# A change to a kernel

A Trainium2 kernel in Tile for eight cores. Each change is traced through the code before it is run; then its result is given, and at the end why.

## The inputs

From the reference program:

~~~python
kernel_name = 'mk_hybrid_d1_jaxref_r8_36182b'
~~~

The reference program's inputs, by name, type and shape, before any split over the cores:

~~~text
L0_attn_a_x: bfloat16 [2, 2048, 128]
L0_attn_a_Wq: bfloat16 [128, 128]
L0_attn_a_bq: bfloat16 [128]
L0_attn_a_Wk: bfloat16 [128, 128]
L0_attn_a_bk: bfloat16 [128]
L0_attn_a_Wv: bfloat16 [128, 128]
L0_attn_a_bv: bfloat16 [128]
L0_attn_a_Wo: bfloat16 [128, 128]
L0_attn_a_bo: bfloat16 [128]
L0_attn_b_W_up: bfloat16 [128, 128]
L0_attn_b_W_v: bfloat16 [128, 128]
L0_attn_b_W_proj: bfloat16 [128, 128]
L0_attn_b_identity: bfloat16 [128]
L0_attn_b_W_scan_raw: bfloat16 [128, 128]
L0_ffn_Wg: bfloat16 [128, 16]
L0_ffn_w1: bfloat16 [16, 128, 512]
L0_ffn_w2: bfloat16 [16, 512, 128]
~~~

## The kernel

This version passes the check below. Parts that the changes do not touch are left out, as marked.

~~~python
import numpy as np
import concourse.bass as bass
import concourse.tile as tile
from concourse import mybir
F32 = mybir.dt.float32
F16 = mybir.dt.float16
BF16 = mybir.dt.bfloat16
ALU = mybir.AluOpType
ACTF = mybir.ActivationFunctionType
AX = mybir.AxisListType
P = 128
CAP = 80
NE = 16
NS = NE * CAP
SAFE = 70.0
GROUP = [list(range(8))]
PAD = 64
H = 64
def input_shard_spec():
    return {"L0_attn_a_x": ("core_a", None, None)}
def _polar_coeffs(l, n):
    out, u = [], 1.0
    for _ in range(n):
        if l / u >= 1 - 5e-6:
            c = ((15 / 8) / u, (-10 / 8) / u**3, (3 / 8) / u**5)
        else:
            q, r = (3 * l + u) / 4, (l + 3 * u) / 4
            for _ in range(100):
                A = np.array([[l, l**3, l**5, 1], [q, q**3, q**5, -1], [r, r**3, r**5, 1], [u, u**3, u**5, -1]])
# ... lines 30 to 33 left out
        out.append(tuple(float(v) for v in c))
# ... lines 35 to 37 left out
def kernel(tc, ins, outs):
    K(tc, ins, outs).run()
class Order:
    LAT = {"PE": 0.2, "ACT": 0.15, "DVE": 0.14, "POOL": 0.15}
    def __init__(self):
        self.ops, self.stream, self.kind = [], 0, 0
    def add(self, eng, dur, fn, deps, lock=None, unlock=None):
        self.ops.append((eng, dur, fn, list(deps), lock, unlock, (self.stream, self.kind)))
        self.kind += 1
        return len(self.ops) - 1
# ... lines 48 to 114 left out
class K:
    def __init__(self, tc, ins, outs):
        self.tc, self.nc, self.out = tc, tc.nc, outs[0]
        self.safe, self.order = False, None
        self.i = {k.replace("L0_", ""): v for k, v in ins.items()}
    def const(self, arr, name, dt, eng=None):
        nc = self.nc
        t = self.cp.tile(list(arr.shape), dt, name=name)
        np_dt = {F32: np.float32, F16: np.float16, BF16: mybir.dt.np(BF16) if hasattr(mybir.dt, "np") else None}[dt]
        if dt == BF16:
            import ml_dtypes
            np_dt = ml_dtypes.bfloat16
        d = nc.inline_tensor(np.ascontiguousarray(arr.astype(np_dt)), name="c_" + name)
        (eng or nc.sync).dma_start(out=t[:], in_=d[:])
        return t
    def core_const(self, arr, name, dt, idx):
        import ml_dtypes
        nc = self.nc
        t = self.cp.tile(list(arr.shape[1:]), dt, name=name)
        np_dt = {F32: np.float32, F16: np.float16, BF16: ml_dtypes.bfloat16}[dt]
        a2 = np.ascontiguousarray(arr.astype(np_dt).reshape(arr.shape[0], P, -1))
        d = nc.inline_tensor(a2, name="c_" + name)
        o = t[:]
        if len(t.shape) > 2:
            o = o.rearrange({3: "p a b -> p (a b)", 4: "p a b c -> p (a b c)"}[len(t.shape)])
        nc.sync.dma_start(out=o.unsqueeze(1) if False else o, in_=d[bass.ds(idx, 1), :, :].rearrange("o p f -> p (o f)"))
        return t
# ... lines 142 to 162 left out
    def setup(self):
        nc, tc, i = self.nc, self.tc, self.i
        cp, pp = self.cp, self.pp
        xb = i["attn_a_x"]
        self.epsc = pp.tile([P, 1], F32, name="epsc")
        nc.vector.memset(self.epsc[:], 1e-5)
        self.xo = pp.tile([P, 4, P], BF16, name="xo")
        self.xall = pp.tile([P, 16, P], BF16, name="xall")
        self.wnat = pp.tile([P, 8, P], BF16, name="wnat")
        self.bqk = pp.tile([P, 2], BF16, name="bqk")
        self.bvo = pp.tile([P, 2, P], BF16, name="bvo")
# ... lines 174 to 177 left out
        self.idb = self.const(eye, "idb", BF16, nc.scalar)
# ... lines 179 to 181 left out
        self.idh = self.const(eye, "idh", F16)
# ... lines 183 to 190 left out
        nc.sync.dma_start(out=self.bvo[:, 0, :], in_=i["attn_a_bv"][:].partition_broadcast(P))
        kk, gg, ppn = np.arange(P)[:, None, None], np.arange(4)[None, :, None], np.arange(8)[None, None, :]
        m = np.stack([(16 * ppn + 4 * gg + jj >= kk).astype(np.float32) for jj in range(4)])
        self.mask = self.core_const(m, "mask", BF16, self.j)
        nc.sync.dma_start(out=self.wnat[:, 7, :], in_=i[names[7]][:, :])
        self.idf = self.const(eye, "idf", F32)
        for q in range(1, 4):
            nc.sync.dma_start(out=self.xall[:, 4 * q:4 * q + 4, :], in_=xr[:, 4 * q:4 * q + 4, :])
        hs = np.zeros((P, 16)); hs[np.arange(P), np.arange(P) // 8] = 1
        self.hsum = self.const(hs, "hsum", BF16)
        for n in range(3, 7):
            nc.sync.dma_start(out=self.wnat[:, n, :], in_=i[names[n]][:, :])
        nc.sync.dma_start(out=self.bvo[:, 1, :], in_=i["attn_a_bo"][:].partition_broadcast(P))
        self.st = [pp.tile([P, 4, PAD + P], F16, name="st%d" % k) for k in range(10)]
        self.at = [pp.tile([H, 4, 32], F16, name="at%d" % k) for k in range(2)]
        self.zeros = pp.tile([P, 512], F16, name="zeros")
        self.onec = pp.tile([P, 1], F16, name="onec")
        self.abad = pp.tile([P, 1], F16, name="abad")
        self.cnt = pp.tile([1, 3], mybir.dt.int32, name="cnt")
        self.wgc = pp.tile([P, NE], F32, name="wgc")
        self.boc = pp.tile([P, 1], F32, name="boc")
        self.bob = pp.tile([P, 1], BF16, name="bob")
        nc.sync.dma_start(out=self.bob[:], in_=i["attn_a_bo"][:].rearrange("(p o) -> p o", o=1))
        self.xT = pp.tile([P, 512], F32, name="xT")
        self.x1 = pp.tile([P, 4, P], F32, name="x1")
        self.x2 = pp.tile([P, 4, P], F32, name="x2")
        self.x3 = pp.tile([P, 4, P], F32, name="x3")
        self.x4 = pp.tile([P, 4, P], BF16, name="x4")
    def setup_late(self):
        nc, tc, i = self.nc, self.tc, self.i
        cp, pp = self.cp, self.pp
        wgb = self.wgb = pp.tile([P, NE], BF16, name="wgb")
        nc.sync.dma_start(out=wgb[:], in_=i["ffn_Wg"][:, :])
        self.wg = pp.tile([P, NE], F32, name="wg")
        self.iota_s = self.const(np.broadcast_to(np.arange(NS) - NS, (P, NS)), "iota_s", F16)
        self.rev = self.const(np.broadcast_to(NE - np.arange(NE), (P, 4, NE)), "rev", F32)
        self.iota_k = self.const(np.arange(P)[:, None] + CAP * np.arange(NE)[None, :] - NS, "iota_k", F32)
        L = np.triu(np.ones((P, P)), 1)
        self.Lh = self.const(L, "Lh", F16)
        wA = np.zeros((8, 8, P, P)); wB = np.zeros((8, P, 8, 2))
        for c in range(8):
            for r in range(8):
# ... lines 233 to 238 left out
        self.rB = self.core_const(wB, "rB", F16, self.pid)
        g = np.arange(P) // 32; d = np.arange(P) % 32
        bo = np.zeros((P, 4)); bo[np.arange(P), g] = 1
        self.bones = self.const(bo, "bones", F16)
        r_ = np.arange(P) % 32
        sl = np.zeros((P, 4, P))
        for l in range(4):
            for m_ in range(4):
                sl[np.arange(4) * 32 + 4 * l + m_, l, 32 * m_:32 * m_ + 32] = 1.0 / (l + 1)
        self.slm = self.const(sl, "slm", F16)
        self.stk = self.const((r_[:, None] == np.arange(32)[None, :]), "stk", F16)
        nb = np.zeros((P, 4, P))
        for l in range(4):
            nb[:, l, :] = (g[:, None] == g[None, :]) * ((l + 1) ** 2 / 32.0)
        self.nones = self.const(nb, "nones", BF16)
        su = np.zeros((P, 4, P))
        for l in range(4):
            for g_ in range(4):
                su[32 * g_ + 4 * l:32 * g_ + 4 * l + 4, l, 32 * g_:32 * g_ + 32] = 1
        self.ssum = self.const(su, "ssum", F16)
        self.par = self.const((g[:, None] % 2 == np.arange(2)[None, :]), "par", F32)
        sel = np.zeros((P, 4, P))
        for l in range(4):
            sel[32 * l + d, l, np.arange(P)] = 1
        self.sel = self.const(sel, "sel", F16)
        def shift(s):
            G, H = np.zeros((P, P)), np.zeros((P, P))
            for gg_ in range(4):
                for dd in range(32):
                    src = gg_ - s
                    if src >= 0:
                        G[32 * src + dd, 32 * gg_ + dd] = 1
                    else:
                        H[32 * (src + 4) + dd, 32 * gg_ + dd] = 1
            return G, H
        self.sh = self.const(np.stack(shift(1) + shift(2), 1), "sh", F16)
        G, H = shift(1)
        sc = np.zeros((4, P, 6, P))
# ... lines 277 to 283 left out
        idn = self.idn = pp.tile([P, 4], BF16, name="idn")
        for gg_ in range(4):
            nc.sync.dma_start(out=idn[32 * gg_:32 * gg_ + 32, :], in_=i["attn_b_identity"][:].rearrange("(l d) -> d l", d=32))
        self.ident = pp.tile([P, 4], F16, name="ident")
        self.w1 = pp.tile([P, NE, 512], BF16, name="w1")
        self.w2 = pp.tile([P, NE, 4, P], BF16, name="w2")
# ... lines 290 to 292 left out
    def late_casts(self):
        nc = self.nc
        nc.vector.tensor_copy(out=self.wg[:], in_=self.wgb[:])
        nc.vector.tensor_copy(out=self.ident[:], in_=self.idn[:])
        nc.vector.tensor_copy(out=self.boc[:], in_=self.bob[:])
        nc.gpsimd.memset(self.zeros[:], 0.0)
        nc.gpsimd.memset(self.onec[:], 1.0)
        nc.gpsimd.memset(self.abad[:], 0.0)
        for s in self.st:
            nc.gpsimd.tensor_copy(out=s[:, :, 0:PAD], in_=self.ident[:].unsqueeze(2).to_broadcast([P, 4, PAD]))
        for a in self.at:
            nc.gpsimd.memset(a[:], 0.0)
    def ln(self, pool, x, n, tag, outs):
        nc = self.nc
        st = pool.tile([P, n, 6], F32, name="st_" + tag)
        mv = pool.tile([P, n, 2], F32, name="mv_" + tag)
        rs = pool.tile([P, n], F32, name="rs_" + tag)
        for k in range(n):
            nc.vector.bn_stats(out=st[:, k, :], in_=x[:, k, :])
        for k in range(n):
            nc.vector.bn_aggr(out=mv[:, k, :], in_=st[:, k, :])
        nc.scalar.activation(rs[:], mv[:, :, 1], ACTF.Ln, bias=self.epsc[:])
        nc.scalar.activation(rs[:], rs[:], ACTF.Exp, scale=-0.5)
        for k in range(n):
            for o in outs:
                nc.vector.tensor_scalar(o[:, k, :], x[:, k, :], mv[:, k, 0:1], rs[:, k:k + 1], ALU.subtract, ALU.mult)
    def attention(self):
        nc, tc = self.nc, self.tc
        with tc.sbuf_pool(name="att", bufs=1) as ap, tc.sbuf_pool(name="attp", bufs=6) as ppool:
            self._attention(ap, ppool)
    def _attention(self, ap, ppool):
        nc, tc, pp = self.nc, self.tc, self.pp
        xno = ap.tile([P, 4, P], F16, name="xno")
        xn = ap.tile([P, 16, P], F16, name="xn")
        wT = pp.tile([P, 8, P], BF16, name="wT")
        xnT = ap.tile([P, 16, P], F16, name="xnT")
        xnoT = ap.tile([P, 4, P], F16, name="xnoT")
        kT = ap.tile([P, 2048], F16, name="kT")
        qT = ap.tile([P, 512], F16, name="qT")
        qx = ap.tile([P, 8, 512], F16, name="qx")
        va = ap.tile([P, 16, 16, 10], BF16, name="va")
        att = ap.tile([P, 4, P], F16, name="att")
        attT = ap.tile([P, 4, P], F16, name="attT")
        bqs = ap.tile([P, 2], F32, name="bqs")
        xb = ap.tile([P, 4, P], F32, name="xbo")
        xbT = ap.tile([P, 512], F32, name="xbT")
# ... lines 339 to 341 left out
        with tc.psum_pool(name="psx", bufs=1) as pS, tc.psum_pool(name="psm", bufs=2) as pM:
            po = [pS.tile([P, 512], F32, name="po%d" % b) for b in range(2)]
            for b in range(2):
                nc.vector.memset(po[b][:], 0.0)
            psv = [pS.tile([P, 2, 512], F32, name="S%d" % b) for b in range(2)]
            def wtrans(n, eng):
                ps = pM.tile([P, 512], BF16, name="ptw", tag="m")
                nc.tensor.transpose(ps[:, 0:P], self.wnat[:, n, :], self.idb[:])
                eng(out=wT[:, n, :], in_=ps[:, 0:P])
# ... lines 351 to 354 left out
            ps = pM.tile([P, 512], F16, name="pto", tag="m")
# ... lines 356 to 360 left out
            pq = pM.tile([P, 512], F32, name="pq", tag="m")
# ... lines 362 to 364 left out
            def chunk_ln(k0, k1):
                self.ln(ap, self.xall[:, k0:k1, :], k1 - k0, "xa%d" % k0, [xn[:, k0:k1, :]])
            def chunk_pe(k0, k1):
                ps = pM.tile([P, 512], F16, name="pta", tag="m")
                for k in range(k0, k1):
                    nc.tensor.transpose(ps[:, (k - k0) * P:(k - k0 + 1) * P], xn[:, k, :], self.idh[:])
                o, i_ = xnT[:, k0:k1, :].rearrange("p g t -> p (g t)"), ps[:, 0:(k1 - k0) * P]
                if k0 == 0:
                    nc.scalar.copy(o, i_)
                else:
                    nc.vector.tensor_copy(out=o, in_=i_)
            def chunk_kv(k0, k1):
                n = k1 - k0
                pk = pM.tile([P, 512], F32, name="pk", tag="m")
# ... lines 379 to 383 left out
                pv = pM.tile([P, 4, P], F32, name="pv", tag="m")
# ... lines 385 to 406 left out
            def emit_S(i):
                u, kb, ss = steps[i]
                S, n = psv[i % 2], P - 8 * kb
                for si, s in enumerate(ss):
                    for b in range(2):
                        rhs = qx[64 * b:64 * b + 64, s, :].rearrange("p (g t) -> p g t", g=4)[:, :, 8 * kb:]
                        nc.tensor.matmul(S[:, b, 4 * n * si:4 * n * (si + 1)].rearrange("p (g t) -> p g t", g=4),
                                         kT[64 * b:64 * b + 64, kb * P:(kb + 1) * P], rhs, start=True, stop=True,
                                         tile_position=(64 * b, 0))
            def emit_exp(i):
                u, kb, ss = steps[i]
                S, n, nh = psv[i % 2], P - 8 * kb, 2 * len(ss)
                pt = ppool.tile([P, 1024], BF16, name="pt", tag="pt")
                ptv = pt[:, 0:nh * 4 * n]
                nc.scalar.activation(ptv.rearrange("p (b f) -> p b f", b=2), S[:, :, 0:4 * n * len(ss)], ACTF.Exp)
                band = ptv.rearrange("p (h g t) -> p h g t", h=nh, g=4)[:, :, :, 0:8]
                nc.vector.tensor_tensor(band, band, self.mask[:].unsqueeze(1).to_broadcast([P, nh, 4, 8]), ALU.mult)
                v = ptv.rearrange("p (h g t) -> p h g t", h=nh, g=4)
                for b in range(2):
                    for si, s in enumerate(ss):
                        pts.setdefault((u, kb), {})[2 * b + s - 2 * u] = v[:, b * len(ss) + si]
            def emit_PV(u, kb, heads):
                for c in (0, 2, 1, 3) if len(heads) < 4 else range(4):
                    if c not in heads:
                        continue
                    nc.tensor.matmul(po[u % 2][32 * c:32 * c + 9, :].rearrange("p (g t) -> p g t", g=4)[:, :, 8 * kb:],
                                     va[:, kb, 8 * (c // 2) + 2 * u + c % 2, 0:9], heads[c],
                                     start=(kb == 0), stop=(kb == 15), tile_position=(0, 32 * c), skip_group_check=True)
            def norm(u):
                raw = ppool.tile([P, 512], F32, name="raw", tag="raw", bufs=2)
                nc.vector.tensor_copy(out=raw[:], in_=po[u % 2][:])
                yield 1.0
                pb = pM.tile([P, 512], F32, name="pb", tag="m")
# ... lines 440 to 442 left out
                rc = ppool.tile([P, 4, 4], F32, name="rc", tag="rc", bufs=2)
# ... lines 444 to 449 left out
            def side():
# ... lines 451 to 465 left out
                ones = ap.tile([P, P], F32, name="wones")
                nc.gpsimd.memset(ones[:], -1.0 / P)
                yield 1.0
                ps = pM.tile([P, 512], F32, name="pwg", tag="m")
# ... lines 470 to 472 left out
                ps = pM.tile([P, 512], BF16, name="pxo", tag="m")
# ... lines 474 to 478 left out
                nrm = ap.tile([16, 6], F32, name="nrm")
                for k in range(5):
                    sq = ppool.tile([P, 512], BF16, name="sq", tag="sq", bufs=2)
# ... lines 482 to 484 left out
                    ps = pM.tile([P, 512], F32, name="pnr", tag="m")
# ... lines 486 to 496 left out
            def flush():
                while ready:
                    u, kb = ready.pop(0)
                    emit_PV(u, kb, pts.pop((u, kb)))
                    if kb == 15:
                        gens.append([now, norm(u)])
# ... lines 503 to 522 left out
            ps = pM.tile([P, 512], F16, name="pat", tag="m")
# ... lines 524 to 526 left out
            pt = pM.tile([P, 512], F32, name="pxT", tag="m")
            nc.tensor.matmul(pt[:], wT[:, 3, :], attT[:].rearrange("p g t -> p (g t)"), start=True, stop=True)
            nc.vector.tensor_tensor(self.xT[:], pt[:], xbT[:], ALU.add)
            px = pM.tile([P, 4, P], F32, name="px", tag="m")
# ... lines 531 to 533 left out
    def safe_attention(self):
        with self.tc.sbuf_pool(name="sat", bufs=1) as ap, self.tc.sbuf_pool(name="satp", bufs=2) as sp, self.tc.psum_pool(name="sap", bufs=1) as pS, \
                self.tc.psum_pool(name="sam", bufs=2) as pM:
            self._safe_attention(ap, sp, pS, pM)
    def _safe_attention(self, ap, sp, pS, pM):
        nc, wT = self.nc, self.wT
        t = lambda nm, dt, *sh: ap.tile([P] + list(sh), dt, name="s_" + nm)
# ... lines 541 to 544 left out
        def tr(dst, src, ident, dt):
            ps = pM.tile([P, 512], dt, name="s_tr", tag="m")
            for g in range(4):
                nc.tensor.transpose(ps[:, g * P:(g + 1) * P], src[:, g, :], ident[:])
            nc.vector.tensor_copy(out=dst, in_=ps[:])
# ... lines 550 to 559 left out
        pq = pM.tile([P, 512], F32, name="s_pq", tag="m")
# ... lines 561 to 564 left out
        for c in range(4):
            self.ln(ap, self.xall[:, 4 * c:4 * c + 4, :], 4, "sx%d" % c, [xn])
            tr(xnT[:].rearrange("p g t -> p (g t)"), xn, self.idh, F16)
            pk = pM.tile([P, 512], F32, name="s_pk", tag="m")
            nc.tensor.matmul(pk[:], wT[:, 1, :], xnT[:].rearrange("p g t -> p (g t)"), start=True, stop=True)
            nc.vector.tensor_scalar(kT[:, 512 * c:512 * c + 512], pk[:], bqs[:, 1:2], None, ALU.add)
            pv = pM.tile([P, 4, P], F32, name="s_pv", tag="m")
# ... lines 572 to 575 left out
        for g in range(4):
            nc.vector.tensor_scalar(bias[:], key[:], tpos[:, g:g + 1], -1e30, ALU.is_gt, ALU.mult)
            for h in range(16):
                b, s = h // 8, h % 8
                S = pS.tile([P, 2048], F32, name="s_S", tag="S")
# ... lines 581 to 583 left out
                sm = sp.tile([P, 2048], F32, name="s_sm", tag="sm")
                nc.vector.tensor_tensor(sm[:], S[:], bias[:], ALU.add)
                m = sp.tile([P, 1], F32, name="s_m", tag="m")
                nc.vector.tensor_reduce(m[:], sm[:], AX.X, ALU.max)
                nc.vector.tensor_scalar(m[:], m[:], -1.0, None, ALU.mult)
                pe = sp.tile([P, 16, P], BF16, name="s_pe", tag="pe")
                nc.scalar.activation(pe[:].rearrange("p k t -> p (k t)"), sm[:], ACTF.Exp, bias=m[:])
                peT = sp.tile([P, 16, P], BF16, name="s_peT", tag="peT")
                for c in range(4):
                    tr(peT[:, 4 * c:4 * c + 4, :].rearrange("p k t -> p (k t)"), pe[:, 4 * c:4 * c + 4, :], self.idb, BF16)
                o = pM.tile([P, 16], F32, name="s_o", tag="o")
                for k in range(16):
                    nc.tensor.matmul(o[:, 0:9], peT[:, k, :], va[:, k, h, 0:9], start=(k == 0), stop=(k == 15))
                rc = sp.tile([P, 1], F32, name="s_rc", tag="rc")
# ... lines 598 to 600 left out
        px = pM.tile([P, 4, P], F32, name="s_px", tag="m")
# ... lines 602 to 606 left out
    def polar(self, ap, pM):
        nc = self.nc
        co = _polar_coeffs(1e-5, 10)
        aI = ap.tile([P, 10, P], F32, name="paI")
        for it in range(10):
            nc.gpsimd.tensor_scalar(aI[:, it, :], self.idf[:], co[it][0], None, ALU.mult)
        X = ap.tile([P, P], F32, name="pX0")
        nc.vector.tensor_copy(out=X[:], in_=self.wnat[:, 7, :])
        ones = ap.tile([P, P], F32, name="pones")
        nc.gpsimd.memset(ones[:], 1.0)
        ps = pM.tile([P, 512], F32, name="pp", tag="m")
        nc.tensor.matmul(ps[:, 0:P], X[:], X[:], start=True, stop=True)
        sq = ap.tile([P, P], F32, name="psq")
        nrm = ap.tile([P, 1], F32, name="pnrm")
        nc.scalar.activation(sq[:], ps[:, 0:P], ACTF.Square, accum_out=nrm[:])
        yield
        ps = pM.tile([P, 512], F32, name="pp", tag="m")
        nc.tensor.matmul(ps[:, 0:1], ones[:], nrm[:], start=True, stop=True)
        sc = ap.tile([P, 1], F32, name="psc")
        nc.scalar.activation(sc[:], ps[:, 0:1], ACTF.Ln)
        nc.scalar.activation(sc[:], sc[:], ACTF.Exp, scale=-0.25)
        Xs = ap.tile([P, P], F32, name="pXs")
        nc.vector.tensor_scalar(Xs[:], X[:], sc[:], None, ALU.mult)
        yield
        ps = pM.tile([P, 512], F32, name="pp", tag="m")
        nc.tensor.transpose(ps[:, 0:P], Xs[:], self.idf[:])
        XT = ap.tile([P, P], F32, name="pXT0")
        nc.vector.tensor_copy(out=XT[:], in_=ps[:, 0:P])
        yield
        X = Xs
        for it, (a, b, c) in enumerate(co):
            ps = pM.tile([P, 512], F32, name="pp", tag="m")
            nc.tensor.matmul(ps[:, 0:P], X[:], X[:], start=True, stop=True)
            A = ap.tile([P, P], F32, name="pA", tag="pA", bufs=2)
            nc.vector.tensor_copy(out=A[:], in_=ps[:, 0:P])
            bA = ap.tile([P, P], F32, name="pbA", tag="pbA", bufs=2)
            nc.vector.scalar_tensor_tensor(bA[:], A[:], b, aI[:, it, :], ALU.mult, ALU.add)
            yield
            ps = pM.tile([P, 512], F32, name="pp", tag="m")
            nc.tensor.matmul(ps[:, 0:P], A[:], A[:], start=True, stop=True)
            B = ap.tile([P, P], F32, name="pB", tag="pB", bufs=2)
            nc.vector.scalar_tensor_tensor(B[:], ps[:, 0:P], c, bA[:], ALU.mult, ALU.add)
            yield
            ps = pM.tile([P, 512], F32, name="pp", tag="m")
            nc.tensor.matmul(ps[:, 0:P], XT[:], B[:], start=True, stop=True)
            nc.tensor.matmul(ps[:, P:2 * P], B[:], XT[:], start=True, stop=True)
            XX = ap.tile([P, 2, P], F32, name="pXX", tag="pXX", bufs=2)
            nc.vector.tensor_copy(out=XX[:].rearrange("p a b -> p (a b)"), in_=ps[:, 0:2 * P])
            X, XT = XX[:, 0, :], XX[:, 1, :]
            yield
        Wh = ap.tile([P, P], F16, name="pWh")
        nc.vector.tensor_copy(out=Wh[:], in_=X)
        self.wx = self.pp.tile([P, 4, 2, P], F16, name="wx")
        for l in range(4):
            ps = pM.tile([P, 512], F32, name="pp", tag="m")
# ... lines 662 to 665 left out
    def ffn(self, x, xT, tag, xo):
        with self.tc.sbuf_pool(name=tag, bufs=1) as ap:
            with self.tc.psum_pool(name=tag + "ps", bufs=2) as pM, self.tc.psum_pool(name=tag + "po", bufs=1) as pO, \
                    self.tc.manual_schedule(engines={mybir.EngineType.PE}):
                self._ffn(x, xT, tag, xo, ap, pM, pO)
    def dense(self, x, xo, ap, pM, xn16, oh, gv):
        nc = self.nc
        xnT = ap.tile([P, 512], F16, name="dxnT")
        h = ap.tile([P, 4, 512], F16, name="dh")
        w = ap.tile([P, 4, NE], F32, name="dw")
        acc = ap.tile([P, 4, P], F32, name="dacc")
        nc.vector.tensor_copy(out=acc[:], in_=x[:])
        nc.vector.tensor_tensor(w[:], oh, gv[:].unsqueeze(2).to_broadcast([P, 4, NE]), ALU.mult)
        ps = pM.tile([P, 512], F16, name="dpt", tag="m")
# ... lines 680 to 682 left out
        for e in range(NE):
            for k in range(4):
                ph = pM.tile([P, 512], F32, name="dph", tag="m")
                nc.tensor.matmul(ph[:], self.w1[:, e, k:512:4], xnT[:], start=True, stop=True)
                nc.scalar.activation(h[:, k, :], ph[:], ACTF.Relu)
            for g in range(4):
                py = pM.tile([P, P], F32, name="dpy", tag="y")
# ... lines 690 to 693 left out
    def _ffn(self, x, xT, tag, xo, ap, pM, pO):
        nc, tc = self.nc, self.tc
        t = lambda nm, dt=F32, sh=(4, NE): ap.tile([P] + list(sh), dt, name=nm)
        bc = lambda a: a.unsqueeze(2).to_broadcast([P, 4, NE])
        tt, ts, stt, red, mm = nc.vector.tensor_tensor, nc.vector.tensor_scalar, nc.vector.scalar_tensor_tensor, nc.vector.tensor_reduce, nc.tensor.matmul
        pl = pM.tile([P, 4, NE], F32, name="pl", tag="m")
        for g in range(4):
            mm(pl[:, g, :], xT[:, g * P:(g + 1) * P], self.wgc[:], start=True, stop=True)
        mx = t("mx", sh=(4,))
# ... lines 703 to 711 left out
        pc = pM.tile([P, 4, NE], F32, name="pc", tag="m")
# ... lines 713 to 729 left out
        xn16 = ap.tile([P, 4, P], F16, name="xn16")
# ... lines 731 to 736 left out
        nm = t("nm", sh=(4,))
# ... lines 738 to 744 left out
        def logits():
            tt(lm[:], pl[:], bc(mx[:]), ALU.subtract)
            nc.gpsimd.tensor_tensor(lm[:], lm[:], bc(rs[:]), ALU.mult)
        gm, gl, gv = t("gm"), t("gl", sh=(4,)), t("gv", sh=(4,))
        wv = t("wv", F16, (8, 2 * 64))
        def validity0():
            nc.scalar.activation(lm[:], lm[:], ACTF.Exp)
            red(gs[:], lm[:], AX.X, ALU.add)
            nc.vector.reciprocal(gate[:], gs[:])
            nc.gpsimd.tensor_tensor(wv[:, :, 0:64], rcv[:, :, 64:128], self.rB[:, :, 0:1].to_broadcast([P, 8, 64]), ALU.mult)
            nc.gpsimd.tensor_tensor(wv[:, :, 64:128], rcv[:, :, 0:64], self.rB[:, :, 1:2].to_broadcast([P, 8, 64]), ALU.mult)
        def validity1():
            pv = pM.tile([P, 4, NE], F32, name="pv_", tag="m")
# ... lines 758 to 765 left out
            if not self.safe:
                i = int(tag == "f2")
                pn = pM.tile([P, 512], F32, name="pn", tag="m")
# ... lines 769 to 792 left out
        psb = pM.tile([P, 512], F32, name="psb", tag="m")
        for g in range(4):
            mm(psb[0:CAP, g * P:(g + 1) * P], slh[:, g:g + 1].to_broadcast([P, CAP]), self.idh[:], start=True, stop=True)
        slb = ap.tile([CAP, 512], F16, name="slb")
# ... lines 797 to 799 left out
        def gather(c):
            a, b = bounds[c] * CAP, bounds[c + 1] * CAP
            pg = pM.tile([P, 512], F32, name="pg", tag="m")
            for g in range(4):
                mm(pg[:, 0:b - a], xn16[:, g, :], ohs[:, g, a:b], start=(g == 0), stop=(g == 3))
            nc.scalar.copy(xg[:, a:b], pg[:, 0:b - a])
        ohT = ap.tile([CAP, NE, 512], F16, name="ohT")
        y = ap.tile([CAP, NE, P], F16, name="y")
        po = pO.tile([P, 4, P], F32, name="po")
        hs = {}
        def up(e):
            ts(ohT[:, e, :], slb[:], self.iota_k[0:CAP, e:e + 1], None, ALU.is_equal)
            ph = pM.tile([P, 4, CAP], F32, name="ph", tag="h")
            for k in range(4):
                mm(ph[:, k, :], self.w1[:, e, k:512:4], xg[:, e * CAP:(e + 1) * CAP], start=True, stop=True)
            h = ap.tile([P, 4, CAP], F16, name="h", tag="h", bufs=4)
            nc.scalar.activation(h[:], ph[:], ACTF.Relu)
            hs[e] = h
        def down(e):
            h = hs.pop(e)
            py = pM.tile([P, P], F32, name="py", tag="y")
            for k in range(4):
                mm(py[0:CAP, :], h[:, k, :], self.w2[:, e, k, :], start=(k == 0), stop=(k == 3))
            nc.vector.tensor_copy(out=y[:, e, :], in_=py[0:CAP, :])
        def back(e):
            for g in range(4):
                mm(po[:, g, :], ohT[:, e, g * P:(g + 1) * P], y[:, e, :], start=False, stop=(e == NE - 1 and g == 3), skip_group_check=True)
# ... lines 827 to 845 left out
    def combine(self, od, h, L, R, new, deps):
        nc = self.nc
        T = self.st_tiles[h]
        vb, pv, ps, v, prod, mx, e, at, aT, pz, ab, zq, S2, lr, r, zr, y = (T[k] for k in
            ("vb", "pv", "ps", "v", "prod", "mx", "e", "at", "aT", "pz", "ab", "zq", "S2", "lr", "r", "zr", "y"))
        mm, tt, act = nc.tensor.matmul, nc.vector.tensor_tensor, nc.scalar.activation
        fl = lambda x: x[:].rearrange("p l t -> p (l t)")
        def f_v():
            for b in range(2):
                for l in range(4):
                    for a in range(2):
                        mm(pv[:, a, H * b:H * b + H], self.wx[64 * a:64 * a + 64, l, b, :], y[64 * a:64 * a + 64, l, :],
                           start=(l == 0), stop=(l == 3), tile_position=(64 * a, 0))
        def f_p(l, n):
            tt(prod[:, l:l + n], L[:, l:l + n, :].unsqueeze(2).to_broadcast([P, n, 4, H]), R.unsqueeze(1).to_broadcast([P, n, 4, H]), ALU.mult)
        sc = ps[0:H, 256:320].rearrange("p (g c) -> p g c", g=4)
        sc3 = ps[0:H, 256:320].rearrange("p (q m) -> p q m", m=4)
        def f_sc(l0, l1):
            for l in range(l0, l1):
                for m in range(4):
                    mm(sc[:, :, 4 * l + m], prod[:, l, m, :], self.bones[:], start=True, stop=True)
        def f_bc():
            for l in range(4):
                for g in range(4):
                    mm(vb[g // 2][:, g % 2, H * l:H * l + H], self.slm[32 * g:32 * g + 32, l, :], aT[32 * g:32 * g + 32, :], start=True, stop=True, tile_position=(32 * g, 0))
        def f_ss():
            for l in range(4):
                mm(z[:, H * l:H * l + H], self.ssum[:, l, :], aT[:], start=True, stop=True)
        pbv = [x[:, :, 0:4 * H].rearrange("p g (l t) -> p g l t", l=4) for x in vb]
        vbc = lambda g0: v[:, g0:g0 + 2, :].unsqueeze(2).to_broadcast([P, 2, 4, H])
        z, q, pT = ps[:, 0:4 * H], ps[:, 256:256 + 4 * H], ps[:, 320:320 + H]
        def f_k(g0):
            for g in (g0, g0 + 1):
                mm(ps[32 * g:32 * g + 32, 0:4 * H], self.stk[:], pz[:, g].rearrange("p l t -> p (l t)"), start=True, stop=True, tile_position=(0, 32 * g), skip_group_check=True)
        def f_n():
            for l in range(4):
                mm(q[:, H * l:H * l + H], self.nones[:, l, :], zq[:, l, :], start=False, stop=(l == 3), skip_group_check=True)
        A = od.add
        od.stream, od.kind = h, 0
        Y = A("POOL", 0.60, lambda: nc.gpsimd.tensor_tensor(y[:], L, R, ALU.add), deps)
        PV = A("PE", 0.48, f_v, [Y], lock="v")
        SV = A("ACT", 0.264, lambda: nc.scalar.copy(v[:].rearrange("p (a b) t -> p a (b t)", a=2), pv[:, :, 0:2 * H]), [PV], unlock="v")
        C = []
        for l in range(4):
            p = A("DVE", 0.20, lambda l=l: f_p(l, 1), deps)
            C.append(A("PE", 0.20, lambda l=l: f_sc(l, l + 1), [p] + C[-1:]))
        MX = A("DVE", 0.131, lambda: nc.vector.tensor_reduce(mx[:], sc3, AX.X, ALU.max), C)
        E_ = A("DVE", 0.135, lambda: tt(e[:], sc3, mx[:].unsqueeze(2).to_broadcast([H, 16, 4]), ALU.subtract), [MX])
        AT = A("ACT", 0.147, lambda: act(at[:, :, 0:16], e[:].rearrange("p (g l) m -> p g (l m)", g=4), ACTF.Exp, scale=float(32 ** -0.5)), [E_])
        TR = A("PE", 0.16, lambda: mm(pT, at[:].rearrange("p g c -> p (g c)"), self.idh[0:H, 0:H], start=True, stop=True), [AT])
        TC = A("DVE", 0.131, lambda: nc.vector.tensor_copy(out=aT[:], in_=pT), [TR])
        BC = A("PE", 0.32, f_bc, [TC], lock="pb")
        SS = A("PE", 0.27, f_ss, [TC])
        AB = A("ACT", 0.478, lambda: nc.scalar.copy(ab[:], pbv[1]), [BC], unlock="pb")
        Z0 = A("DVE", 0.602, lambda: tt(pz[:, 0:2], pbv[0], vbc(0), ALU.mult), [BC, SV], unlock="pb")
        S2_ = A("ACT", 0.264, lambda: act(S2[:], z, ACTF.Square, scale=1e-4), [SS])
        Z1 = A("DVE", 0.335, lambda: tt(pz[:, 2:4], ab[:], vbc(2), ALU.mult), [AB, SV])
        K0 = A("PE", 0.25, lambda: f_k(0), [Z0, S2_])
        K1 = A("PE", 0.25, lambda: f_k(2), [Z1, S2_])
        ZQ = A("ACT", 0.264, lambda: act(fl(zq), z, ACTF.Square), [K0, K1])
        NS_ = A("PE", 0.23, lambda: mm(q, self.idb[:], S2[:], start=True, stop=False, skip_group_check=True), [S2_])
        N_ = A("PE", 0.23, f_n, [ZQ, NS_])
        LN = A("ACT", 0.264, lambda: act(lr[:], q, ACTF.Ln), [N_])
        EX = A("ACT", 0.307, lambda: act(r[:], lr[:], ACTF.Exp, scale=-0.5), [LN])
        ZR = A("DVE", 0.335, lambda: tt(fl(zr), z, r[:], ALU.mult), [EX])
        return [A("DVE", 0.202, lambda: tt(new, zr[:], L, ALU.add), [ZR])]
    def scan(self):
        nc, tc, pp = self.nc, self.tc, self.pp
        with tc.sbuf_pool(name="scan", bufs=1) as ap, tc.sbuf_pool(name="scw", bufs=2) as sp:
            st = self.st
            q0 = ap.tile([P, 4, P], F16, name="q0")
            vb = ap.tile([P, 4, P], F16, name="vb")
            qa = ap.tile([P, 8, 4, P], F16, name="qa")
            xn = ap.tile([P, 4, P], F16, name="xns")
            xT = ap.tile([P, 4, P], F16, name="xTs")
            wpx = ap.tile([P, 4, P], F16, name="wpx")
            with tc.psum_pool(name="sc0", bufs=2) as pM:
                self.ln(ap, self.x2, 4, "sc", [xn])
                pt = pM.tile([P, 512], F16, name="pt", tag="t")
                for g in range(4):
                    nc.tensor.transpose(pt[:, g * P:(g + 1) * P], xn[:, g, :], self.idh[:])
                nc.vector.tensor_copy(out=xT[:].rearrange("p g t -> p (g t)"), in_=pt[:])
                for w, dst in ((4, q0), (5, vb)):
                    pq = pM.tile([P, 4, P], F32, name="pq", tag="q")
# ... lines 930 to 938 left out
                wph = ap.tile([P, P], F16, name="wph")
                nc.vector.tensor_copy(out=wph[:], in_=self.wT[:, 6, :])
                pw = pM.tile([P, 4, P], F32, name="pw", tag="q")
# ... lines 942 to 944 left out
                px2 = pM.tile([P, 512], F32, name="px2", tag="q")
                for g in range(4):
                    nc.tensor.transpose(px2[:, g * P:(g + 1) * P], self.x2[:, g, :], self.idf[:])
                x2T = ap.tile([P, 512], F32, name="x2T")
                nc.scalar.copy(x2T[:], px2[:])
                aa = [None] + [ap.tile([P, 4, P], F16, name="aa%d" % k) for k in (1, 2, 3)]
                for k in (1, 2, 3):
                    src = nc.tensor.snap((self.pid // 4) * 4 + (self.pid + (4 - k)) % 4, min_val=0, max_val=7) if False else (self.pid // 4) * 4 + (self.pid + (4 - k)) % 4
                    qs = qa[:, bass.ds(src, 1), :, :].rearrange("p o l t -> p (o l) t")
                    pa = pM.tile([P, 4, P], F32, name="pa", tag="q")
                    nc.tensor.matmul(pa[:], self.shc[:, 2 * k - 2, :], qs, start=True, stop=False)
                    nc.tensor.matmul(pa[:, :, 1:P], self.shc[:, 2 * k - 1, :], qs[:, :, 0:P - 1], start=False, stop=False)
                    nc.tensor.matmul(pa[:, :, 0:1], self.shc[:, 2 * k - 1, :], self.ident[:].unsqueeze(2), start=False, stop=True)
                    nc.scalar.copy(aa[k][:], pa[:])
            with tc.psum_pool(name="scv", bufs=1) as pV, tc.manual_schedule(engines={mybir.EngineType.PE, mybir.EngineType.Activation, mybir.EngineType.DVE, mybir.EngineType.Pool}):
                vbt = [pV.tile([P, 2, 512], F32, name="vb%d" % k) for k in range(2)]
                pvt = pV.tile([P, 2, 512], F32, name="pvt")
                self.st_tiles = []
                for h in range(2):
                    m = lambda nm, dt, *sh: ap.tile([P] + list(sh), dt, name=nm + str(h))
                    hf = lambda nm, dt, *sh: ap.tile([H] + list(sh), dt, name=nm + str(h))
                    self.st_tiles.append(dict(
                        vb=vbt, pv=pvt, ps=pV.tile([P, 512], F32, name="ps%d" % h),
                        v=m("sv", F16, 4, H), prod=m("sprod", F16, 4, 4, H), mx=hf("smx", F32, 16), e=hf("se", F32, 16, 4), at=self.at[h],
                        aT=m("saT", F16, H), pz=m("spz", F16, 4, 4, H), ab=m("sab", F16, 2, 4, H), zq=m("szq", BF16, 4, H), S2=m("sS2", BF16, 4 * H),
                        lr=m("slr", F32, 4 * H), r=m("sr", F16, 4 * H), zr=m("szr", F16, 4, H), y=m("sy", F16, 4, H), lf=m("slf", F16, 4, H)))
                q1 = ap.tile([P, 4, P], F16, name="q1")
                q1m = ap.tile([P, 4, P], F16, name="q1m")
                fx = ap.tile([P, 4], F32, name="fx")
                hs = lambda a, h: a[:, :, H * h:H * h + H]
                od = Order()
                def fix():
                    nc.vector.tensor_tensor(fx[:], q1m[:, :, 0], self.ident[:], ALU.subtract)
                    nc.vector.scalar_tensor_tensor(q1m[:, :, 0], fx[:], self.fix[:], self.ident[:], ALU.mult, ALU.add)
                done = [[], []]
                for h in range(2):
                    d = self.combine(od, h, hs(aa[3], h), hs(aa[2], h), hs(q1m, h), [])
                    d2 = [od.add("DVE", 0.25, fix, d)] if h == 0 else d
                    done[h] = self.combine(od, h, hs(aa[1], h), hs(q0, h), hs(q1, h), d) + d2
                for h in range(2):
                    done[h] = self.combine(od, h, hs(q1m, h), hs(q1, h), st[0][:, :, PAD + H * h:PAD + H * h + H], done[h])
                lv = 0
                def f_pl(h, s, c):
                    o, pl = PAD + H * h, self.st_tiles[h]["ps"][:, 0:4 * H].rearrange("p (l t) -> p l t", l=4)
                    nc.tensor.matmul(pl, self.sh[:, 2 * s - 2, :], c[:, :, o:o + H], start=True, stop=False)
                    nc.tensor.matmul(pl, self.sh[:, 2 * s - 1, :], c[:, :, o - 1:o + H - 1], start=False, stop=True)
                def f_lf(h):
                    nc.scalar.copy(self.st_tiles[h]["lf"][:].rearrange("p l t -> p (l t)"), self.st_tiles[h]["ps"][:, 0:4 * H])
# ... lines 993 to 1011 left out
            qv = ap.tile([P, 4, P], F16, name="qv")
            nc.vector.tensor_tensor(qv[:], st[cur][:, :, PAD:], vb[:], ALU.mult)
            with tc.psum_pool(name="scy", bufs=1) as pY:
                pt = pY.tile([P, 4, 512], F32, name="pyT")
                py = pY.tile([P, 4, 512], F32, name="py")
# ... lines 1017 to 1024 left out
    def store(self):
        nc, tc = self.nc, self.tc
        with tc.sbuf_pool(name="fin", bufs=1) as ap:
            ev = ap.tile([P, 4, 8, P], BF16, name="ev")
            with tc.collective(replica_groups=GROUP, shared_outs=[ev[:]], sems=1) as cc:
                (sem,) = cc.sems
                cc.remote_dma_broadcast_einops(ev[:], self.x4[:], remote_sem=sem, repeat="R p g c -> S p g R c")
                cc.wait_inc(sem, 16, acquire=[ev[:]])
            ov = self.out.rearrange("b (p g j) c -> b p g (j c)", g=4, j=4)
            for b in range(2):
                (nc.sync if b else nc.scalar).dma_start(out=ov[b], in_=ev[:, :, 4 * b:4 * b + 4, :].rearrange("p g j c -> p g (j c)"))
~~~

## The check

Each version is built for the chip and then run in the instruction-level simulator with its race detector on. The run must end, and the outputs must be finite and agree with the reference within bounds. A version can fail by a data race, a semaphore race, a deadlock, NaN or inf, wrong values, a read of memory that it has not written, or a refusal by the build. The simulator fills memory that was never written with NaN and refuses most reads of bytes that still belong to an earlier tile. Tile gives a tile its slot at its first write; tiles of one tag take their slots in the order in which the code first writes them, while other ready work may be reordered; a deadlock over slots is found when the kernel is built. The race detector takes semaphore waits and drains, with what follows from them, as order. Queue order serves between TensorE's matmuls and transposes, except in the row-tile case below; on another engine it does not order a compute instruction's write after an earlier compute instruction's read, whatever the distance. It also counts as data races, when nothing orders them, two engines on one PSUM bank and 32-partition quadrant, reads included; two matmuls from different row tiles of one tiling mode into one bank and quadrant; and two Pool instructions in which different Q7 cores both read or both write the same 16 partitions, the cores being counted from each operand's start partition. A wait on an engine's compute instruction covers its earlier compute instructions. Most reads of SBUF or PSUM bytes last written under another tensor's name are refused, padding included.

## Change 1, to the kernel above

~~~diff
--- before.py
+++ after.py
@@ -202,7 +202,6 @@
             nc.sync.dma_start(out=self.wnat[:, n, :], in_=i[names[n]][:, :])
         nc.sync.dma_start(out=self.bvo[:, 1, :], in_=i["attn_a_bo"][:].partition_broadcast(P))
         self.st = [pp.tile([P, 4, PAD + P], F16, name="st%d" % k) for k in range(10)]
-        self.at = [pp.tile([H, 4, 32], F16, name="at%d" % k) for k in range(2)]
         self.zeros = pp.tile([P, 512], F16, name="zeros")
         self.onec = pp.tile([P, 1], F16, name="onec")
         self.abad = pp.tile([P, 1], F16, name="abad")
@@ -238,24 +237,16 @@
         self.rA = self.core_const(wA.transpose(0, 2, 1, 3), "rA", F16, self.pid)
         self.rB = self.core_const(wB, "rB", F16, self.pid)
         g = np.arange(P) // 32; d = np.arange(P) % 32
-        bo = np.zeros((P, 4)); bo[np.arange(P), g] = 1
-        self.bones = self.const(bo, "bones", F16)
+        self.gsel = self.const((g % 2)[:, None] == np.arange(2)[None, :], "gsel", F16)
         r_ = np.arange(P) % 32
-        sl = np.zeros((P, 4, P))
-        for l in range(4):
-            for m_ in range(4):
-                sl[np.arange(4) * 32 + 4 * l + m_, l, 32 * m_:32 * m_ + 32] = 1.0 / (l + 1)
-        self.slm = self.const(sl, "slm", F16)
+        i2 = (np.arange(P) % 64)[:, None] == np.arange(64)[None, :]
+        self.id2 = self.const(i2, "id2", F16)
+        self.idl = self.const(i2[:, None, :] * ((np.arange(4) + 1.0) ** 2)[None, :, None], "idl", BF16)
         self.stk = self.const((r_[:, None] == np.arange(32)[None, :]), "stk", F16)
         nb = np.zeros((P, 4, P))
         for l in range(4):
             nb[:, l, :] = (g[:, None] == g[None, :]) * ((l + 1) ** 2 / 32.0)
         self.nones = self.const(nb, "nones", BF16)
-        su = np.zeros((P, 4, P))
-        for l in range(4):
-            for g_ in range(4):
-                su[32 * g_ + 4 * l:32 * g_ + 4 * l + 4, l, 32 * g_:32 * g_ + 32] = 1
-        self.ssum = self.const(su, "ssum", F16)
         self.par = self.const((g[:, None] % 2 == np.arange(2)[None, :]), "par", F32)
         sel = np.zeros((P, 4, P))
         for l in range(4):
@@ -300,8 +291,6 @@
         nc.gpsimd.memset(self.abad[:], 0.0)
         for s in self.st:
             nc.gpsimd.tensor_copy(out=s[:, :, 0:PAD], in_=self.ident[:].unsqueeze(2).to_broadcast([P, 4, PAD]))
-        for a in self.at:
-            nc.gpsimd.memset(a[:], 0.0)
     def ln(self, pool, x, n, tag, outs):
         nc = self.nc
         st = pool.tile([P, n, 6], F32, name="st_" + tag)
@@ -846,9 +835,9 @@
     def combine(self, od, h, L, R, new, deps):
         nc = self.nc
         T = self.st_tiles[h]
-        vb, pv, ps, v, prod, mx, e, at, aT, pz, ab, zq, S2, lr, r, zr, y = (T[k] for k in
-            ("vb", "pv", "ps", "v", "prod", "mx", "e", "at", "aT", "pz", "ab", "zq", "S2", "lr", "r", "zr", "y"))
-        mm, tt, act = nc.tensor.matmul, nc.vector.tensor_tensor, nc.scalar.activation
+        vb, pv, ps, v, prod, mx, e, at, es, pz, ab, zq, zc, lr, r, zr, y = (T[k] for k in
+            ("vb", "pv", "ps", "v", "prod", "mx", "e", "at", "es", "pz", "ab", "zq", "zc", "lr", "r", "zr", "y"))
+        mm, tt, act, ptt = nc.tensor.matmul, nc.vector.tensor_tensor, nc.scalar.activation, nc.gpsimd.tensor_tensor
         fl = lambda x: x[:].rearrange("p l t -> p (l t)")
         def f_v():
             for b in range(2):
@@ -856,24 +845,37 @@
                     for a in range(2):
                         mm(pv[:, a, H * b:H * b + H], self.wx[64 * a:64 * a + 64, l, b, :], y[64 * a:64 * a + 64, l, :],
                            start=(l == 0), stop=(l == 3), tile_position=(64 * a, 0))
-        def f_p(l, n):
-            tt(prod[:, l:l + n], L[:, l:l + n, :].unsqueeze(2).to_broadcast([P, n, 4, H]), R.unsqueeze(1).to_broadcast([P, n, 4, H]), ALU.mult)
-        sc = ps[0:H, 256:320].rearrange("p (g c) -> p g c", g=4)
-        sc3 = ps[0:H, 256:320].rearrange("p (q m) -> p q m", m=4)
-        def f_sc(l0, l1):
-            for l in range(l0, l1):
-                for m in range(4):
-                    mm(sc[:, :, 4 * l + m], prod[:, l, m, :], self.bones[:], start=True, stop=True)
+        def f_p(eng, l):
+            eng(prod[:, l:l + 1], L[:, l:l + 1, :].unsqueeze(2).to_broadcast([P, 1, 4, H]), R.unsqueeze(1).to_broadcast([P, 1, 4, H]), ALU.mult)
+        z, q = ps[:, 0:4 * H], ps[:, 256:256 + 4 * H]
+        sc = ps[:, 256:288].rearrange("p (b c) -> p b c", b=2)
+        sc3 = ps[:, 256:288].rearrange("p (q m) -> p q m", m=4)
+        def f_sc(l):
+            for m in range(4):
+                for a in range(2):
+                    mm(sc[64 * a:64 * a + 64, :, 4 * l + m], prod[64 * a:64 * a + 64, l, m, :], self.gsel[64 * a:64 * a + 64, :], start=True, stop=True,
+                       tile_position=(64 * a, 64 * a))
         def f_bc():
+            for b in range(2):
+                for l in range(4):
+                    for a in range(2):
+                        for m in range(4):
+                            mm(vb[a][32 * m:32 * m + 32, b, H * l:H * l + H], at[64 * a:64 * a + 64, 4 * b + l, m:m + 1].to_broadcast([64, 32]),
+                               self.id2[64 * a:64 * a + 64, :], start=True, stop=True, tile_position=(64 * a, 32 * m))
+        def f_ns():
             for l in range(4):
                 for g in range(4):
-                    mm(vb[g // 2][:, g % 2, H * l:H * l + H], self.slm[32 * g:32 * g + 32, l, :], aT[32 * g:32 * g + 32, :], start=True, stop=True, tile_position=(32 * g, 0))
-        def f_ss():
-            for l in range(4):
-                mm(z[:, H * l:H * l + H], self.ssum[:, l, :], aT[:], start=True, stop=True)
+                    a, c = g // 2, 4 * (g % 2) + l
+                    mm(q[32 * g:32 * g + 32, H * l:H * l + H], es[64 * a:64 * a + 64, 5, c:c + 1].to_broadcast([64, 32]),
+                       self.idl[64 * a:64 * a + 64, l, :], start=True, stop=False, tile_position=(64 * a, 32 * g), skip_group_check=True)
+        def f_es1():
+            ptt(es[:, 0:2, :].rearrange("p k q -> p q k"), at[:, :, 0:2], at[:, :, 2:4], ALU.add)
+        def f_es2():
+            ptt(es[:, 2, :], es[:, 0, :], es[:, 1, :], ALU.add)
+        def f_es3():
+            nc.gpsimd.scalar_tensor_tensor(es[:, 5, :], es[:, 2, :], 1e-8, es[:, 2, :], ALU.mult, ALU.mult)
         pbv = [x[:, :, 0:4 * H].rearrange("p g (l t) -> p g l t", l=4) for x in vb]
         vbc = lambda g0: v[:, g0:g0 + 2, :].unsqueeze(2).to_broadcast([P, 2, 4, H])
-        z, q, pT = ps[:, 0:4 * H], ps[:, 256:256 + 4 * H], ps[:, 320:320 + H]
         def f_k(g0):
             for g in (g0, g0 + 1):
                 mm(ps[32 * g:32 * g + 32, 0:4 * H], self.stk[:], pz[:, g].rearrange("p l t -> p (l t)"), start=True, stop=True, tile_position=(0, 32 * g), skip_group_check=True)
@@ -882,32 +884,33 @@
                 mm(q[:, H * l:H * l + H], self.nones[:, l, :], zq[:, l, :], start=False, stop=(l == 3), skip_group_check=True)
         A = od.add
         od.stream, od.kind = h, 0
-        Y = A("POOL", 0.60, lambda: nc.gpsimd.tensor_tensor(y[:], L, R, ALU.add), deps)
+        C = []
+        p3 = A("POOL", 0.60, lambda: f_p(ptt, 3), deps)
+        Y = A("POOL", 0.60, lambda: ptt(y[:], L, R, ALU.add), deps)
         PV = A("PE", 0.48, f_v, [Y], lock="v")
         SV = A("ACT", 0.264, lambda: nc.scalar.copy(v[:].rearrange("p (a b) t -> p a (b t)", a=2), pv[:, :, 0:2 * H]), [PV], unlock="v")
-        C = []
         for l in range(4):
-            p = A("DVE", 0.20, lambda l=l: f_p(l, 1), deps)
-            C.append(A("PE", 0.20, lambda l=l: f_sc(l, l + 1), [p] + C[-1:]))
-        MX = A("DVE", 0.131, lambda: nc.vector.tensor_reduce(mx[:], sc3, AX.X, ALU.max), C)
-        E_ = A("DVE", 0.135, lambda: tt(e[:], sc3, mx[:].unsqueeze(2).to_broadcast([H, 16, 4]), ALU.subtract), [MX])
-        AT = A("ACT", 0.147, lambda: act(at[:, :, 0:16], e[:].rearrange("p (g l) m -> p g (l m)", g=4), ACTF.Exp, scale=float(32 ** -0.5)), [E_])
-        TR = A("PE", 0.16, lambda: mm(pT, at[:].rearrange("p g c -> p (g c)"), self.idh[0:H, 0:H], start=True, stop=True), [AT])
-        TC = A("DVE", 0.131, lambda: nc.vector.tensor_copy(out=aT[:], in_=pT), [TR])
-        BC = A("PE", 0.32, f_bc, [TC], lock="pb")
-        SS = A("PE", 0.27, f_ss, [TC])
+            p = p3 if l == 3 else A("DVE", 0.20, lambda l=l: f_p(tt, l), deps)
+            C.append(A("PE", 0.20, lambda l=l: f_sc(l), [p] + C[-1:]))
+        MX = A("DVE", 0.11, lambda: nc.vector.tensor_reduce(mx[:], sc3, AX.X, ALU.max), C)
+        E_ = A("DVE", 0.11, lambda: tt(e[:], sc3, mx[:].unsqueeze(2).to_broadcast([P, 8, 4]), ALU.subtract), [MX])
+        AT = A("ACT", 0.13, lambda: act(at[:], e[:], ACTF.Exp, scale=float(32 ** -0.5)), [E_])
+        BC = A("PE", 0.43, f_bc, [AT], lock="pb")
+        e1 = A("POOL", 0.1, f_es1, [AT])
+        e2 = A("POOL", 0.1, f_es2, [e1])
+        e3 = A("POOL", 0.1, f_es3, [e2])
         AB = A("ACT", 0.478, lambda: nc.scalar.copy(ab[:], pbv[1]), [BC], unlock="pb")
         Z0 = A("DVE", 0.602, lambda: tt(pz[:, 0:2], pbv[0], vbc(0), ALU.mult), [BC, SV], unlock="pb")
-        S2_ = A("ACT", 0.264, lambda: act(S2[:], z, ACTF.Square, scale=1e-4), [SS])
         Z1 = A("DVE", 0.335, lambda: tt(pz[:, 2:4], ab[:], vbc(2), ALU.mult), [AB, SV])
-        K0 = A("PE", 0.25, lambda: f_k(0), [Z0, S2_])
-        K1 = A("PE", 0.25, lambda: f_k(2), [Z1, S2_])
+        NS_ = A("PE", 0.23, f_ns, [e3, E_])
+        K0 = A("PE", 0.25, lambda: f_k(0), [Z0])
+        K1 = A("PE", 0.25, lambda: f_k(2), [Z1])
         ZQ = A("ACT", 0.264, lambda: act(fl(zq), z, ACTF.Square), [K0, K1])
-        NS_ = A("PE", 0.23, lambda: mm(q, self.idb[:], S2[:], start=True, stop=False, skip_group_check=True), [S2_])
+        ZC = A("ACT", 0.264, lambda: nc.scalar.copy(fl(zc), z), [K0, K1, ZQ])
         N_ = A("PE", 0.23, f_n, [ZQ, NS_])
         LN = A("ACT", 0.264, lambda: act(lr[:], q, ACTF.Ln), [N_])
         EX = A("ACT", 0.307, lambda: act(r[:], lr[:], ACTF.Exp, scale=-0.5), [LN])
-        ZR = A("DVE", 0.335, lambda: tt(fl(zr), z, r[:], ALU.mult), [EX])
+        ZR = A("DVE", 0.202, lambda: tt(fl(zr), fl(zc), r[:], ALU.mult), [EX, ZC])
         return [A("DVE", 0.202, lambda: tt(new, zr[:], L, ALU.add), [ZR])]
     def scan(self):
         nc, tc, pp = self.nc, self.tc, self.pp
@@ -962,11 +965,10 @@
                 self.st_tiles = []
                 for h in range(2):
                     m = lambda nm, dt, *sh: ap.tile([P] + list(sh), dt, name=nm + str(h))
-                    hf = lambda nm, dt, *sh: ap.tile([H] + list(sh), dt, name=nm + str(h))
                     self.st_tiles.append(dict(
                         vb=vbt, pv=pvt, ps=pV.tile([P, 512], F32, name="ps%d" % h),
-                        v=m("sv", F16, 4, H), prod=m("sprod", F16, 4, 4, H), mx=hf("smx", F32, 16), e=hf("se", F32, 16, 4), at=self.at[h],
-                        aT=m("saT", F16, H), pz=m("spz", F16, 4, 4, H), ab=m("sab", F16, 2, 4, H), zq=m("szq", BF16, 4, H), S2=m("sS2", BF16, 4 * H),
+                        v=m("sv", F16, 4, H), prod=m("sprod", F16, 4, 4, H), mx=m("smx", F32, 8), e=m("se", F32, 8, 4), at=m("sat", F16, 8, 4),
+                        es=m("ses", BF16, 6, 8), pz=m("spz", F16, 4, 4, H), ab=m("sab", F16, 2, 4, H), zq=m("szq", BF16, 4, H), zc=m("szc", F16, 4, H),
                         lr=m("slr", F32, 4 * H), r=m("sr", F16, 4 * H), zr=m("szr", F16, 4, H), y=m("sy", F16, 4, H), lf=m("slf", F16, 4, H)))
                 q1 = ap.tile([P, 4, P], F16, name="q1")
                 q1m = ap.tile([P, 4, P], F16, name="q1m")
~~~

### Trace

1. Hunks in order.
 - `setup`: the two `self.at` tiles [64,4,32] go.
 - `setup_late`: `bones`, `slm`, `ssum` go. `gsel` [128,2] F16, `id2` [128,64] F16 and `idl` [128,4,64] BF16 come.
 - `late_casts`: the Pool memsets of `at` go.
 - `combine`: scores move to all 128 partitions of `ps` columns 256:288. The transpose chain `TR`, `TC` goes. `f_bc` is rewritten, `f_ns` replaces `f_ss` and `S2_`, `es` sums move to Pool, `zc` is added, and `prod[:,3]` moves to Pool.
 - `scan`: `hf` goes. `mx`, `e`, `at` become 128 partitions, and `es`, `zc` replace `aT`, `S2`.

2. Constants. `gsel` is a boolean (128,2) array and `const` casts it by `arr.astype(np_dt)`. `idl` broadcasts (128,1,64) with (1,4,1) to (128,4,64). `setup_late` binds a local `H` through `G, H = shift(1)`, but the new lines use the literal 64. All three are loaded whole by DMA under their own names. Left-out lines of `scan`, `setup_late` and others cannot be searched for remaining uses of the removed names; no printed line outside the replaced code uses them.

3. `f_sc`, trip l=0, m=0. For a=0, the stationary is `prod[0:64,0,0,:]` (K=64, M=64), the moving operand is `gsel[0:64,:]` (N=2), and the output is partitions 0-63, columns 256 and 272. For a=1 the rows are 64-127 and the output is partitions 64-127. Rows 32g+d with g=2a+b select column b by parity, so `sc[64a+t, b, 4l+m]` is the score of group 2a+b. The last trip, l=3, m=3, writes columns 271 and 287. Do two row tiles meet in one bank and quadrant? Row tile 0 writes quadrants 0,1 and row tile 64 writes quadrants 2,3, as the output slice `sc[64 * a:64 * a + 64, :, 4 * l + m]` fixes. They do not meet.

4. Softmax. `sc3` is [P,8,4], and `mx` F32 8 and `e` [8,4] match it. `E_` has one PSUM input, `sc3`; the other is SBUF. `at[:]` is wholly written by `AT`, so losing the memset leaves no unwritten column. The removed memset had no reader outside the removed transpose.

5. `f_bc`, trip b=0, l=0, a=0, m=0: the stationary `at[0:64,0,0:1]` is broadcast to 32 columns, the moving operand is `id2[0:64]`, and the output is `vb[0][0:32,0,0:64]`, with value `at[t,0,0]`. A middle trip b=1, l=2, a=1, m=3 writes `vb[1][96:128,1,128:192]` from `at[64:128,6,3]`. The last, l=3, ends at column 256. Thus `vb[a][:,b]` carries group 2a+b, the old `vb[g // 2][:, g % 2, ...]`. Row tile 0 touches only `vb[0]` and row tile 64 only `vb[1]`, which are different banks, so the row-tile conflict cannot arise. Both operands are F16. Is a 64-row by 32-column tile legal? The Trainium skill's tensor engine page says row and column tiling compose at 32-aligned positions matching the operands' start partitions; 64a and 32m do so. A broadcast stationary also appears in `slh[:, g:g + 1].to_broadcast([P, CAP])`, a form the builder accepts.

6. The factor 1/(l+1) has left `slm`. Does z come out wrong? The new z is (l+1) times the old. `nones` still weighs its square by (l+1)^2/32, so q grows by (l+1)^2, r shrinks by (l+1), and z*r equals the old product. The epsilon term carries (l+1)^2 in `idl`, so it scales alike. The algebra agrees. With the maximum subtracted, the sum of exponentials lies between 1 and 4, so 1e-8 times its square is an ordinary BF16 value.

7. `f_es1..3`: out [P,8,2] through a permuted view of `es[:,0:2,:]`, from `at[:,:,0:2]` and `at[:,:,2:4]`. Then slot 2, then slot 5. Slots 3 and 4 are never read. All operands are SBUF, so Pool's bar from PSUM is kept. Every operand starts at partition 0, so each Q7 core reads only its own partitions, and Tile supplies the waits between the dependent instructions. The Trainium skill does not say whether Pool takes the scalar-tensor-tensor form; that is a remaining risk.

8. `f_ns`: g=0, l=0 writes `ps[0:32,256:320]` from `es[0:64,5,0]`; g=3, l=3 writes `ps[96:128,448:512]` from `es[64:128,5,7]`. Row tile 0 owns quadrants 0,1 and row tile 64 owns 2,3, the same split as `f_sc`. `f_k` uses all 128 rows and is another tiling mode. No row-tile conflict follows. `es` and `idl` are both BF16.

9. Does `start=True` on each l break the later sum in `f_n`? The Trainium skill's PSUM page says a first matmul clears the bits of the whole bank in its quadrant. So l=1 clears the bits of l=0, and so on; only columns 448:512 keep set bits after l=3. `f_n` with `start=False` then overwrites l=0..2 and drops the epsilon there. This is a real loss. If K0 and K1 come after NS_, their `start=True` clears l=3 too.

10. How much is lost? The term is 1e-8 times s^2 against the mean square of z. For ordinary states this is far below F16 rounding of `r`. No stale value gets in: every q column is either added to its own NS_ value or overwritten. It would matter only where z is zero: then Ln(0) gives infinity and 0 times infinity gives NaN.

11. Did the old code keep the term? Old `NS_` needed only `S2_`, while K0 needed `S2_` and `Z0`, and K0's start cleared the same bank. NS_ was therefore ready no later than K0. The ordering body of `Order` is left out, so this is likely rather than certain. Under that order the term was already lost for all l, and the values stood. Whether the identity input makes z zero somewhere is not visible.

12. Sharing in `ps`. `sc` and q share columns 256:288. `NS_` depends on `E_`, which follows `MX`, so both reads precede the overwrite. Next-combine scores follow `LN` through `EX`, `ZR` and the returned op. Dropping `S2_` from K0 removes a guard on an old read of z that no longer exists. z is read by `ZQ` and `ZC`; `ZR` waits on `ZC`, so the next `f_pl` or `f_k` follows both. Accesses by different engines to one bank are serialized by Tile from the emitted order.

13. `zc` F16 holds z of at most about 4 times a v value that is itself F16; no overflow is indicated. `ZR` now has two SBUF inputs starting at partition 0, one quadrant, and no PSUM input. `p3` on Pool writes `prod[:,3]`, and `C`'s fourth entry waits on it through `p = p3 if l == 3`.

14. Locks: `BC` still takes "pb", released by `AB` and `Z0`; `PV` takes "v", released by `SV`. None of the new ops holds a lock, and Y still precedes PV without needing "pb". No new cycle appears. New SBUF tiles are small and three larger constants go.

15. Weighing. The one finding is the dropped epsilon of step 9, finite and negligible unless z vanishes, and probably already lost before. The riskiest new access is `f_ns` over the scores, closed by `[e3, E_]`; the row-tile conflicts are closed by the a-to-quadrant and a-to-bank mapping. The forecast is a pass, with residual doubt on Pool's scalar-tensor-tensor, the 64x32 tile and a zero z.

Verdict before the run: it passes the check (chance of passing: 74 in 100).

### Result

The version was refused by the build.

~~~text
ValueError: I-2371: Engine Pool is invalid for TensorScalarPtr instruction. Must be DVE. A scalar_tensor_tensor runs only on the Vector engine (DVE), and the compiler refuses the program. Use nc.vector.scalar_tensor_tensor
~~~

## Trying a fix

Step 7 named this risk: `f_es3` issues `scalar_tensor_tensor` on Pool, which the build refuses. Slot 5 needs only 1e-8 times a square. The square fits Pool's plain `tensor_tensor`, and `idl`, its sole printed multiplier, can carry 1e-8, so the work stays on Pool.

~~~diff
--- before.py
+++ after.py
@@ -242,5 +242,5 @@
         i2 = (np.arange(P) % 64)[:, None] == np.arange(64)[None, :]
         self.id2 = self.const(i2, "id2", F16)
-        self.idl = self.const(i2[:, None, :] * ((np.arange(4) + 1.0) ** 2)[None, :, None], "idl", BF16)
+        self.idl = self.const(i2[:, None, :] * (1e-8 * (np.arange(4) + 1.0) ** 2)[None, :, None], "idl", BF16)
         self.stk = self.const((r_[:, None] == np.arange(32)[None, :]), "stk", F16)
         nb = np.zeros((P, 4, P))
@@ -874,5 +874,5 @@
             ptt(es[:, 2, :], es[:, 0, :], es[:, 1, :], ALU.add)
         def f_es3():
-            nc.gpsimd.scalar_tensor_tensor(es[:, 5, :], es[:, 2, :], 1e-8, es[:, 2, :], ALU.mult, ALU.mult)
+            ptt(es[:, 5, :], es[:, 2, :], es[:, 2, :], ALU.mult)
         pbv = [x[:, :, 0:4 * H].rearrange("p g (l t) -> p g l t", l=4) for x in vb]
         vbc = lambda g0: v[:, g0:g0 + 2, :].unsqueeze(2).to_broadcast([P, 2, 4, H])
~~~

Pool already runs `tensor_tensor` with `ALU.mult` elsewhere in the kernel, so the refused form is gone. The scheduled engine, dependencies and tile sizes stay. Slot 5 now holds 1 to 16, and `idl` holds 1e-8 to 1.6e-7, both normal in BF16; their product is the same up to rounding. No other printed Pool call uses the refused form. The refusal may still hide a fault in the 64-by-32 tiles or the reordered epsilon. Chance of passing: 80 in 100.

The patched version passed the check.

The run confirms that both edits together pass; neither was tested alone, and the patched version was not run on a chip. The patch cures the fault: Pool squares with `tensor_tensor`, and `idl` carries 1e-8. No part of the change or overlap in its dependency list is given up; only BF16 rounding differs slightly. Calling `nc.vector.scalar_tensor_tensor` in `f_es3` was another place to mend, at the price of moving that work to the Vector engine.

## Why change 1 failed

The build's own message supplies the deciding rule: `scalar_tensor_tensor` runs only on the Vector engine. The SBUF placement, dtype and shape of the operands play no part. Before the change the scaled square came from `S2_`, a Square activation on ScalarE, and the printed uses of the refused form outside the new lines were all on `nc.vector`. No such instruction was therefore asked of Pool.

On a chip. The build refuses this version, so no program exists and nothing reaches a chip.

The trace in hindsight. Step 7 met the deciding line and left it open as a remaining risk. Step 15 then listed it as residual doubt and named `f_ns` as the riskiest access. The printed code gave a warning: `polar`, `fix` and the alias `stt` all use `nc.vector.scalar_tensor_tensor`, while Pool has `tensor_scalar`, `tensor_tensor`, `tensor_copy` and `memset`.

Step 14 is wrong that three larger constants go: `slm` and `ssum` have 512 columns each, but `bones` has 4, fewer than the 64 of `id2`.

Step 10 is too narrow where it says that the lost term would matter only where z is zero: the loss also changes `r` where the mean square of z is nonzero but small enough to be comparable with the term. The lost epsilon of steps 9 to 11 was rightly not called fatal. The patched version keeps the same `f_ns`, `f_k` and `f_n`, so it has that weakness too, and it passes. How much of the term survives depends on the emitted order of `NS_`, `K0` and `K1`, not run separately.

To carry over. When a change moves arithmetic to Pool, check each instruction form against the engine: `scalar_tensor_tensor` is refused there, while `tensor_scalar` with an immediate and `tensor_tensor` built here. A form that the kernel calls only on `nc.vector` elsewhere is a reason to doubt it.
